# A change to a kernel

A Trainium2 kernel in raw Bass. Each change is traced through the code before it is run; then its result is given, and at the end why.

## The inputs

The reference program's inputs, by name, type and shape:

~~~text
x: float32 [6250, 128]
src: int32 [100000]
dst: int32 [100000]
edge_attr_32: float32 [100000, 32]
edge_weight: float32 [100000]
L0_gnn_W1: float32 [128, 128]
L0_gnn_b1: float32 [128]
L0_gnn_W2: float32 [128, 1]
L0_gnn_b2: float32 [1]
L0_gnn_W4: float32 [128, 128]
L0_gnn_b4: float32 [128]
L1_gnn_W0: float32 [128, 128]
L1_gnn_b0: float32 [128]
L1_gnn_W1: float32 [128, 128]
L1_gnn_b1: float32 [128]
L1_gnn_attention: float32 [2, 4, 32]
L1_gnn_scale: float32 [2, 4, 32]
L1_gnn_offset: float32 [2, 4, 32]
L2_gnn_Wq: float32 [128, 128]
L2_gnn_bq: float32 [128]
L2_gnn_Wk: float32 [128, 128]
L2_gnn_bk: float32 [128]
L2_gnn_Wv: float32 [128, 128]
L2_gnn_bv: float32 [128]
L2_gnn_We: float32 [32, 8]
L2_gnn_be: float32 [8]
L2_gnn_Wo: float32 [128, 128]
L2_gnn_bo: float32 [128]
L2_gnn_ln1_g: float32 [128]
L2_gnn_ln1_b: float32 [128]
L2_gnn_W1: float32 [128, 512]
L2_gnn_b1: float32 [512]
L2_gnn_W2: float32 [512, 128]
L2_gnn_b2: float32 [128]
L2_gnn_ln2_g: float32 [128]
L2_gnn_ln2_b: float32 [128]
L3_gnn_W1: float32 [128, 128]
L3_gnn_a_src1: float32 [4, 32]
L3_gnn_a_dst1: float32 [4, 32]
L3_gnn_b1: float32 [128]
L3_gnn_W2: float32 [128, 128]
L3_gnn_a_src2: float32 [4, 32]
L3_gnn_a_dst2: float32 [4, 32]
L3_gnn_b2: float32 [128]
~~~

## The kernel

This version passes the check below. Parts that the changes do not touch are left out, as marked.

~~~python
import concourse.bass as bass
from concourse import mybir
from contextlib import ExitStack
F32 = mybir.dt.float32
I32 = mybir.dt.int32
BF16 = mybir.dt.bfloat16
ALU = mybir.AluOpType
ACT = mybir.ActivationFunctionType
AX = mybir.AxisListType
N = 6250
E = 100000
D = 128
P = 128
# ... lines 14 to 20 left out
KB = 7
KG = NB // KB
# ... lines 23 to 28 left out
ZS = 3
ROW = 132
ITEM = 138
TURN = {0: 0, 2: 1, 3: 2, 4: 3}
# ... lines 33 to 35 left out
GW = [256, 136, 264, 136, 136]
VO = [128, 0, 128, 0, 0]
SW = [129, 136, 144, 136, 136]
ZW = [ROW, ROW, ROW, 4, 4]
GMAX, SMAX = max(GW), max(SW)
# ... lines 41 to 45 left out
    def __init__(self, sem, start=0):
        self.sem, self.count = sem, start
# ... lines 48 to 51 left out
def build(nc, a, out):
    with ExitStack() as ctx:
        def sb(name, shape, dt=F32):
            return ctx.enter_context(nc.sbuf_tensor(name, shape, dt))
        def sem(name):
            return ctx.enter_context(nc.semaphore(name))
        def dram(name, shape, dt=F32):
            return nc.dram_tensor(name, shape, dt, kind="Internal").ap()
        table = {p: dram(f"table{p}", [NP, GW[p]]) for p in TURN}
        dst_table = [dram(f"dst_table{p}", [NP, ZW[p]]) for p in range(5)]
# ... lines 62 to 71 left out
        rows = sb("rows", [P, 2 * B * GMAX])
# ... lines 73 to 76 left out
        X = sb("X", [P, NB, D])
        aux = sb("aux", [P, NB, 136])
        src = sb("src", [P, CH + 2 * B], I32)
        cont = sb("cont", [P, CH])
        digits = sb("digits", [P, CH])
        colf = sb("colf", [P, P])
        place = sb("place", [P, 2, B], I32)
        spot = sb("spot", [P, B])
        ew = sb("ew", [P, CH])
        bias = sb("bias", [P, len(BIAS), D])
        ident = sb("ident", [P, P])
        ones = sb("ones", [P, P])
        onesb = sb("onesb", [P, P], BF16)
        bias3 = sb("bias3", [P, 2 * D], BF16)
        bias3f = sb("bias3f", [P, 2 * D], BF16)
        lncol = sb("lncol", [P, 2])
        chains = [sb(f"chain{k}", [P, P]) for k in range(2)]
        fars = [sb(f"far{k}", [P, P]) for k in range(2)]
        WA = [sb(f"WA{p}", [P, 256 if p < 3 else 136]) for p in range(5)]
        Wv = sb("Wv", [P, D])
        Wo = sb("Wo", [P, D])
        W1 = sb("W1", [P, 4 * D])
        W2 = sb("W2", [P, 4, D])
        Web = sb("Web", [P, 32])
        beb = sb("beb", [P, 8])
        b2b = sb("b2b", [P, 1])
        b1c = sb("b1c", [P, 4])
        eps = sb("eps", [P, 2])
        attr = sb("attr", [P, 2, B * 32])
        idx = sb("idx", [P, 2, B], I32)
        cg = sb("cg", [P, 2, B])
        nf = sb("nf", [P, 8 * (B + 1) + 1])
        sc = sb("sc", [P, 8 * (B + 1)])
        fm = sb("fm", [P, 8 * (B + 1)])
        mx = sb("mx", [P, 8 * (B + 1)])
        df = sb("df", [P, 8 * (B + 1)])
        wt = sb("wt", [P, 2, B])
        nidx = sb("nidx", [P, 3, NB + KB], I32)
        indeg = sb("indeg", [P, NB])
        small = sb("small", [P, 12, 56])
        fixi = sb("fixi", [P, 4], I32)
        fixr = sb("fixr", [P, SMAX])
        fixm = sb("fixm", [P, 4, 8])
        fixk = sb("fixk", [P, 16])
        zrow = sb("zrow", [P, ROW])
# ... lines 122 to 127 stand in the diff
        t1 = rows[:, o + KB * P:o + 2 * KB * P].rearrange("p (b d) -> p b d", d=P)
        t2 = rows[:, o + 2 * KB * P:o + 3 * KB * P].rearrange("p (b d) -> p b d", d=P)
        o += 3 * KB * P
        zsts = [rows[:, o + k * KB * ROW:o + (k + 1) * KB * ROW] for k in range(ZS)]
        slim_at = 4 * KB * P
        x1s = [t2, rows[:, o:o + KB * P].rearrange("p (b d) -> p b d", d=P)]
        yq = rows[:, o + KB * P:o + 2 * KB * P].rearrange("p (b d) -> p b d", d=P)
        mixed = [t1, yq]
        dflat = dstf[:, :, :, :].rearrange("p s b d -> p (s b d)")
        hT = dflat[:, 0:4 * KB * P].rearrange("p (c n) -> p c n", c=4)
        sflat = small[:, :, :].rearrange("p a b -> p (a b)")
        halves = small[:, 7, 0:KB * 6].rearrange("p (b k) -> p b k", k=6)
        spreadv = small[:, 8, 0:KB * 2].rearrange("p (b k) -> p b k", k=2)
        ntile = B * P
        LB = CH // 7
        def hot(tile, at, w):
            half = B * w // 2
            return tile[:, at:at + half].bitcast(BF16).rearrange("p (b w) -> p b w", b=B)
        def hot_turned(tile, at, w):
            half = B * w // 2
            return tile[:, at:at + half].bitcast(BF16).rearrange("p (w b) -> p w b", b=B)
        dsti = ebuf[:, 0:CH].bitcast(I32)
        dstF = ebuf[:, CH:2 * CH]
        coli = ebuf[:, 2 * CH:2 * CH + P].bitcast(I32)
        nodei = ebuf[:, 2 * CH + P:2 * CH + P + NB].bitcast(I32)
        numbers_at = 2 * B * ITEM
        numbers = hot_turned(ebuf, numbers_at, P)
        hotS = hot_turned(ebuf, numbers_at + ntile // 2, P)
        hotSH = hot_turned(ebuf, 0, NB)
        early_hotS = [hotS, hot_turned(ebuf, 2240, P)]
        early_hotSH = [hotSH, hot_turned(ebuf, 2240 + ntile // 2, NB)]
        mark = ebuf[:, numbers_at + ntile // 2:numbers_at + ntile // 2 + CH]
        ex = df
        o = numbers_at + ntile
        tmpm = ebuf[:, o:o + P]
        tmp2 = ebuf[:, o + P:o + 2 * P]
        nodef = ebuf[:, o + 256:o + 256 + NB]
        cnt = ebuf[:, o + 306:o + 306 + NB]
        base = ebuf[:, o + 356:o + 356 + NB]
        incl = ebuf[:, o + 406:o + 406 + NB]
        has = ebuf[:, o + 456:o + 456 + NB]
        scr = ebuf[:, o + 506:o + 506 + NB]
        endf = ebuf[:, o + 556:o + 556 + NB]
        highi = dflat[:, 0:CH].bitcast(I32)
        highf = dflat[:, CH:2 * CH]
# ... lines 173 to 178 left out
        dhotL = [hot_turned(rows, s * ntile // 2, P) for s in range(2)]
        dhotH = [hot_turned(rows, ntile + s * (B * NB // 2), NB) for s in range(2)]
        o = ntile + B * NB
        dlowb = rows[:, o:o + CH // 2].bitcast(BF16)
        dhighb = rows[:, o + CH // 2:o + CH].bitcast(BF16)
        o += CH
        dcnt = rows[:, o:o + NB]
        dincl = rows[:, o + 64:o + 64 + NB]
        begf = rows[:, o + 128:o + 128 + NB]
        dends = rows[:, o + 192:o + 192 + NB]
        dhas = rows[:, o + 256:o + 256 + NB]
        dscr = rows[:, o + 320:o + 320 + NB]
# ... lines 191 to 194 left out
        o = 2 * B * GMAX - 5 * D
        parts3f = [rows[:, o + k * D:o + (k + 1) * D].bitcast(BF16) for k in range(3)]
        rest3f = rows[:, o + 3 * D:o + 5 * D]
        outer = dflat[:, 512:512 + 2 * ITEM].rearrange("p (e k) -> p e k", k=ITEM)
        cslast = [outer[:, e, ITEM - 1:ITEM] for e in range(2)]
        hotL = [hot_turned(rows, s * ntile // 2, P) for s in range(2)]
        same = [hot(rows, ntile + s * ntile // 2, P) for s in range(2)]
        hotH = [hot_turned(rows, 2 * ntile + s * (B * NB // 2), NB) for s in range(2)]
        o = 2 * ntile + B * NB
        picked = rows[:, o:o + B * NB].rearrange("p (b w) -> p b w", w=NB)
        o += B * NB
        lows = [hot(msg, s * ntile // 2, P) for s in range(2)]
        hotT = [sums[:, s * ntile:(s + 1) * ntile].rearrange("p (b w) -> p b w", b=B) for s in range(2)]
        aflat = attr[:, :, :].rearrange("p s k -> p (s k)")
        endT = aflat[0:NB, 0:P]
        cell = aflat[:, 0:CH].rearrange("p (w b) -> p w b", b=16)
        payload = ebuf[:, 0:2 * B * ITEM].rearrange("p (s b k) -> p s b k", s=2, b=B)
        srows = [rows[:, k * (B + 1) * ITEM:(k + 1) * (B + 1) * ITEM].rearrange("p (b k) -> p b k", k=ITEM) for k in range(3)]
        attrT = rows[:, 3 * (B + 1) * ITEM:3 * (B + 1) * ITEM + 512]
        exqs = [rows[:, 6760 + k * 64:6760 + k * 64 + 4 * (B + 1)] for k in range(2)]
        ssums = [sums[:, 0:B * 136], sums[:, B * 136:2 * B * 136], dflat[:, 1792:1792 + B * 136]]
        psA = ctx.enter_context(nc.psum_tensor("psA", [P, 4096], F32))
        psMf = psA[:, 0:2048]
        psM = psMf.rearrange("p (a b) -> p a b", b=512)
        psT = psA[:, 2048:3072]
        psX = psA[:, 3072:4096]
        msgp = psA[:, 0:B * max(FW)]
        gated = psA[:, 2 * D:(B + 2) * D]
        exq = psA[:, B * max(FW):B * max(FW) + 8 * (B + 1)]
        chain_msg = psA[:, 0:(B + 1) * 132]
        chain_gate = rows[:, 5120:5120 + (B + 1) * 132]
        chain_exq = psA[:, 2048:2048 + 4 * (B + 1)]
        held = psA[:, 2048:2048 + B * D].rearrange("p (b d) -> p b d", d=D)
        heldS = psA[:, 0:B * ROW].rearrange("p (b d) -> p b d", d=ROW)
        seen_at = 2048
        seenf = psA[:, seen_at:seen_at + CH]
        seen = seenf.rearrange("p (w b) -> p w b", b=16)
        earlier = psA[:, seen_at + CH:seen_at + CH + P]
        nodep = psA[:, seen_at + CH + P:seen_at + CH + P + 1]
        lowg = psA[:, seen_at + CH + P + 1:seen_at + CH + P + 1 + 7 * B]
        RANKS = [(0, 10, 3072), (10, B, 3584)]
        cells = psA[:, 3968:3968 + NB]
        dcells = psM[:, 3, 0:NB]
        AR = 11
        msg_at = [j * ROW for j in range(AR)] + [1536 + j * ROW for j in range(B - AR)]
        w2p = psA[:, 2048 + B * D:2048 + B * D + D]
        mm256 = psMf[:, 0:KB * 256].rearrange("p (b d) -> p b d", d=256)
        mmX = psX[:, 0:KB * D].rearrange("p (b d) -> p b d", d=D)
        mmO = psMf[:, 0:KB * D].rearrange("p (b d) -> p b d", d=D)
        mmH = psMf[:, 0:KB * D].rearrange("p (b d) -> p b d", d=D)
        mmA = psMf[:, KB * D:KB * (D + 8)].rearrange("p (b d) -> p b d", d=8)
        loaded_first = sem("loaded_first")
        loaded = sem("loaded")
        dst_in = sem("dst_in")
        src_in = sem("src_in")
# ... lines 250 to 255 stand in the diff
        dbase_asked = sem("dbase_asked")
        dbase_sums = sem("dbase_sums")
        attr_ready = sem("attr_ready")
        sort_open = sem("sort_open")
        payload_ready = sem("payload_ready")
        held_copied = sem("held_copied")
        ones_ready = sem("ones_ready")
        keys_in = sem("keys_in")
        sorted_landed = [sem(f"sorted_landed{k}") for k in range(3)]
        sorted_used = sem("sorted_used")
        pass_saved = [sem(f"pass_saved{k}") for k in range(3)]
        front_step = sem("front_step")
        gates_ready = sem("gates_ready")
        states_turned = sem("states_turned")
        weighed = sem("weighed")
        tail_scaled = sem("tail_scaled")
        zeroed = sem("zeroed")
        slim_zeroed = sem("slim_zeroed")
        zero_tile = sem("zero_tile")
        pool_const = sem("pool_const")
        consts = sem("consts")
        ends_ready = sem("ends_ready")
        endsT_ready = sem("endsT_ready")
        ends_copied = sem("ends_copied")
        ends_saved = sem("ends_saved")
        diag_ready = sem("diag_ready")
        diag_done = sem("diag_done")
        chains_ready = sem("chains_ready")
        first_ready = sem("first_ready")
        first_end = sem("first_end")
        index_ready = sem("index_ready")
        fix1_ready = sem("fix1_ready")
        keys_ready = sem("keys_ready")
        lowT_done = sem("lowT_done")
        lowT_copied = sem("lowT_copied")
        low_saved = sem("low_saved")
        hist_ready = sem("hist_ready")
        hist_used = sem("hist_used")
        base_asked = sem("base_asked")
        base_sums = sem("base_sums")
        base_ready = sem("base_ready")
        place_ready = sem("place_ready")
        sort_out = [sem(f"sort_out{s}") for s in range(2)]
        built = sem("built")
        prefix_done = sem("prefix_done")
# ... lines 301 to 318 left out
        dve_step = sem("dve_step")
# ... lines 320 to 367 left out
        n_mm = sem("n_mm")
# ... lines 369 to 373 left out
        tab_saved = sem("tab_saved")
        dtab_saved = sem("dtab_saved")
        scattered = [sem(f"scattered{k}") for k in range(ZS)]
# ... lines 377 to 383 left out
        def zslot(ph, g):
            if ph < 3:
                return zsts[g % ZS]
            return dflat[:, slim_at + g % ZS * KB * 4:slim_at + (g % ZS + 1) * KB * 4]
# ... lines 388 to 390 left out
        def scattered_at(ph, g):
            turns = -(-(KG - g % ZS) // ZS)
            return 16 * KB * (ph * turns + g // ZS + 1)
# ... lines 394 to 400 left out
        def _(sp):
# ... lines 402 to 478 left out
            for ph in range(6):
                if ph < 5:
                    for g in range(KG if ph else 0):
                        sp.wait_ge(n_stage, KG * ph + g + 1)
                        if ph != 1:
                            sp.dma_start(table[ph].rearrange("(b p) w -> p b w", p=P)[:, grp(g), :],
                                         stage[:, 0:KB * GW[ph]].rearrange("p (b w) -> p b w", b=KB)).then_inc(tab_saved, 16)
                        sp.dma_start(dst_table[ph].rearrange("(b p) w -> p b w", p=P)[:, grp(g), :],
                                     zslot(ph, g)[:, 0:KB * ZW[ph]].rearrange("p (b w) -> p b w", b=KB)).then_inc(dtab_saved, 16)
# ... lines 488 to 508 left out
                for g in range(KG - ZS, KG):
                    sp.wait_ge(scattered[g % ZS], scattered_at(ph, g))
                if ph == 0:
                    sp.wait_ge(diag_done, 1)
                if ZW[ph] == 4:
                    sp.dma_start(dflat[:, 0:CH * 4], view.rearrange("p c d -> p (c d)")).then_inc(slim_in, 16)
                if ZW[ph] == ROW:
# ... lines 516 to 539 left out
        def _(pool):
# ... lines 541 to 554 left out
            pool.affine_select(out=ident[:, :], in_=ident[:, :], compare_op=ALU.not_equal, fill=1.0, base=0,
                               pattern=[[-1, P]], channel_multiplier=1).then_inc(pool_const, 1)
            pool.affine_select(out=tmpm, in_=ones[:, :], compare_op=ALU.is_gt, fill=0.0, base=0,
                               pattern=[[1, P]], channel_multiplier=-1).then_inc(pool_const, 1)
            pool.affine_select(out=tmp2, in_=ones[:, :], compare_op=ALU.is_gt, fill=0.0, base=0,
                               pattern=[[-1, P]], channel_multiplier=1).then_inc(pool_const, 1)
            def scatter_edges():
                for g in range(NG):
                    s = g % 2
                    pool.wait_ge(payload_ready, g + 1)
                    pool.wait_ge(place_ready, g + 1)
                    for j in range(B):
                        pool.indirect_dma_start(by_src[:, :], bass.IndirectOffsetOnAxis(ap=place[:, s, j:j + 1], axis=0),
                                                payload[:, s, j, :], None).then_inc(sort_out[s], 16)
            def gather_sums(ph, g):
                w = SW[ph - 1]
                order = 2 if ph == 2 else 0
                if g >= NS:
                    pool.wait_ge(nrow_used, KG * (ph - 1) + g - NS + 1)
                for b in range(KB):
                    k = g * KB + b
                    pool.indirect_dma_start(nrows[g % NS][:, b * w:(b + 1) * w], None, states[ph - 1][:, :],
                                            bass.IndirectOffsetOnAxis(ap=nidx[:, order, k:k + 1], axis=0)).then_inc(nrow_in[g % NS], 16)
            def spread_rows(ph, g):
                pool.wait_ge(n_stage, KG * ph + g + 1)
                for b in range(KB):
                    k = g * KB + b
                    pool.indirect_dma_start(spread[ph][:, :], bass.IndirectOffsetOnAxis(ap=nidx[:, 1, k:k + 1], axis=0),
                                            zslot(ph, g)[:, b * ZW[ph]:(b + 1) * ZW[ph]], None,
                                            bounds_check=EP - 1, oob_is_err=False).then_inc(scattered[g % ZS], 16)
            for ph in range(6):
                if ph == 0:
                    pool.wait_ge(index_ready, 1)
                    pool.wait_ge(zeroed, 16 * NG)
                if ph == 1:
                    pool.wait_ge(empty_rows, 48)
                ahead = 4 if ph == 3 else 3
                for k in range(KG + ahead):
                    if ph and k < KG:
                        gather_sums(ph, k)
                    if ph < 5 and k >= ahead:
                        spread_rows(ph, k - ahead)
                if ph == 5:
                    continue
                if ph == 0:
                    pool.wait_ge(first_ready, 1)
# ... lines 601 to 607 stand in the diff
                    for g in range(KG - ZS, KG):
                        pool.wait_ge(scattered[g % ZS], scattered_at(ph, g))
                if ph == 1:
                    spreads_landed()
                    scatter_edges()
                    pool.wait_ge(firstsrc_ready, 1)
                    pool.wait_ge(ends1_saved, 16)
                    pool.indirect_dma_start(firstk[:, 0:1], None, ends_src[:, :],
                                            bass.IndirectOffsetOnAxis(ap=fixi[:, 2:3], axis=0)).then_inc(first1_end, 16)
                    pool.wait_ge(order_ready, 1)
# ... lines 618 to 624 stand in the diff
                            pool.wait_ge(idx_staged, g + (1 + TURN[ph] * (NG + 2)))
                            pool.wait_ge(rows_used, g + (1 + TURN[ph] * NG))
                            if g == 1 and ph < 3:
                                spreads_landed()
                            for j in range(B):
                                at = (s * B + j) * GW[ph]
                                pool.indirect_dma_start(rows[:, at:at + GW[ph]], None, table[ph][:, :],
                                                        bass.IndirectOffsetOnAxis(ap=idx[:, s, j:j + 1], axis=0)).then_inc(rows_landed[s], 16)
                    for s in range(2):
                        pool.wait_ge(sums_saved[s], 16 + 16 * IT * (TURN[ph] + 1))
                    pool.wait_ge(fix1_ready, 1)
                k = 2 if ph == 1 else 1
                pool.indirect_dma_start(fixr[:, 0:SW[ph]], None, states[ph][:, :],
                                        bass.IndirectOffsetOnAxis(ap=fixi[:, k:k + 1], axis=0)).then_inc(fix_in, 16)
                pool.wait_ge(fix_ready, ph + 1)
                pool.indirect_dma_start(states[ph][:, :], bass.IndirectOffsetOnAxis(ap=fixi[:, k:k + 1], axis=0),
                                        fixr[:, 0:SW[ph]], None).then_inc(fix_out, 16)
                pool.wait_ge(fix_out, 16 * (ph + 1))
        @block.tensor
        def _(pe):
            def turn(blocks, src_of):
                for b in range(blocks):
                    last = pe.transpose(psT[:, b * P:(b + 1) * P], src_of(b), ident[:, :])
                return last
            pe.wait_ge(pool_const, 8)
            pe.wait_ge(consts, 1)
            pe.matmul(dcells, ident[:, :], zrow[:, 0:NB], start=True, stop=True)
            pe.matmul(cells, ident[:, :], zrow[:, 0:NB], start=True, stop=True)
            for g in range(NG):
                s = g % 2
                pe.wait_ge(dhist_ready, g + 1)
                for j in range(B):
                    m = pe.matmul(dcells, dhotL[s][:, :, j], dhotH[s][:, :, j], start=False, stop=True, skip_group_check=True)
                m.then_inc(dhist_used, 1)
            pe.matmul(dcells, ident[:, :], zrow[:, 0:NB], start=False, stop=True, skip_group_check=True).then_inc(dhist_done, 1)
            pe.wait_ge(dbase_asked, 1)
            pe.matmul(psX[:, 0:NB], tmpm, dcnt, start=True, stop=True)
            pe.matmul(psX[:, 64:64 + NB], ones[:, :], dcnt, start=True, stop=True).then_inc(dbase_sums, 1)
            pe.wait_ge(ends_ready, 1)
            pe.transpose(psX[0:NB, 128:128 + P], dends, ident[:, :]).then_inc(endsT_ready, 1)
            pe.wait_ge(keys_ready, 1)
            for b in range(7):
                m = pe.transpose(psT[0:LB, b * P:(b + 1) * P], lowf[:, b * LB:(b + 1) * LB], ident[:, :])
            m.then_inc(lowT_done, 1)
            pe.wait_ge(loaded_first, 16 * FIRST_LOADS)
# ... lines 670 to 815 left out
                            for q in range(4):
                                w = P if q < 3 else 64
                                m = pe.transpose(psT[0:w, q * P:(q + 1) * P], attr[:, s, q * P:q * P + w], ident[:, :])
                            m.then_inc(attr_turned, 1)
                            pe.wait_ge(attr_copied, g + 2)
                            pe.wait_ge(ebias_kept, g + 1)
                            for q in range(4):
                                w = P if q < 3 else 64
                                m = pe.matmul(psX[:, q * 32:q * 32 + w // 4], attrT[0:w, q * P:(q + 1) * P], Web[0:w, 0:w // 4],
                                              start=True, stop=True)
                            m.then_inc(ebias_done, 1)
                H, F, d1 = HEADS[ph], FW[ph], HD1[ph]
                last = sums[:, (B + B - 1) * SW[ph]:2 * B * SW[ph]]
                pe.wait_ge(sums_ready, NG * (ph + 1))
                if ph == 0:
                    pe.matmul(psX[:, 0:F], chains[0][:, :], last[:, 0:F], start=True, stop=True).then_inc(st_carry, 1)
                    source_bases()
                    continue
                pe.wait_ge(st_diag, ph)
                for k in range(H // 4):
                    m = pe.matmul(psM[:, k, :], ones[:, :], dflat[:, k * 512:(k + 1) * 512], start=True, stop=True)
                m.then_inc(st_max, 1)
                pe.wait_ge(st_exp, ph)
                for h in range(H):
                    m = pe.transpose(psM[:, 2 + h // 4, h % 4 * P:(h % 4 + 1) * P], dflat[:, 1024 + h * P:1024 + (h + 1) * P], ident[:, :])
                m.then_inc(st_turn, 1)
                pe.wait_ge(st_copy, ph)
                for h in range(H):
                    m = pe.matmul(psX[:, h * d1:(h + 1) * d1], dflat[:, 2048 + h * P:2048 + (h + 1) * P],
                                  last[:, h * d1:(h + 1) * d1], start=True, stop=True)
                m.then_inc(st_carry, 1)
        @block.scalar
        def _(act):
            n = [0]
            def load_first(dst_ap, src_ap):
                act.dma_start(dst_ap, src_ap).then_inc(loaded_first, 16)
            def load_bias(how, name):
                how(bias[:, bb(name), :], a[name].rearrange("(o d) -> o d", o=1).to_broadcast([P, D]))
            act.wait_ge(zero_tile, 5)
            act.wait_ge(dst_in, 48)
            load_first(WA[0][:, 0:D], a["L0_gnn_W1"])
            load_first(WA[0][:, D:2 * D], a["L0_gnn_W4"])
            load_bias(load_first, "L0_gnn_b1")
            load_bias(load_first, "L0_gnn_b4")
            load_first(X[:, 0:NB - 1, :], a["x"][0:(NB - 1) * P, :].rearrange("(b p) d -> p b d", p=P))
            load_first(X[0:ROWS, NB - 1, :], a["x"][(NB - 1) * P:N, :])
# ... lines 862 to 870 stand in the diff
                act.wait_ge(lowT_done, 1)
                act.activation(lowT[:, 0:4, :].rearrange("r b c -> r (b c)"), psT[0:LB, 0:512], ACT.Copy)
                act.activation(lowT[:, 4:7, :].rearrange("r b c -> r (b c)"), psT[0:LB, 512:7 * P], ACT.Copy).then_inc(lowT_copied, 1)
            def source_ends():
                act.wait_ge(ends1_T, 1)
                act.wait_ge(ends_saved, 16)
                act.activation(endT, psT[0:NB, 0:P], ACT.Copy).then_inc(ends1_copied, 1)
            def payloads():
                act.wait_ge(ones_ready, 1)
                act.wait_ge(ew_in, 48)
                act.wait_ge(src_in, 48)
                for g in range(NG):
                    s, ce = g % 2, slice(g * B, (g + 1) * B)
                    act.wait_ge(dst_used, 2 + NG + g + 1)
                    if g >= 2:
                        act.wait_ge(sort_out[s], 16 * B * (g // 2))
                    act.activation(payload[:, s, :, 0:ROW].rearrange("p b (h d) -> p b h d", d=33)[:, :, :, 0:32],
                                   heldS[:, :, 0:D].rearrange("p b (h d) -> p b h d", d=32), ACT.Copy)
                    act.activation(payload[:, s, :, ROW:ROW + 4], heldS[:, :, D:ROW], ACT.Copy).then_inc(held_copied, 1)
                    act.activation(payload[:, s, :, ITEM - 2], ew[:, ce], ACT.Copy)
                    act.activation(payload[:, s, :, ITEM - 1], src[:, ce], ACT.Copy).then_inc(payload_ready, 1)
            def sorted_pass():
                n = 4 * (B + 1)
                def exponentials(g):
                    act.wait_ge(scores_ready, NG + g + 1)
                    act.activation(exqs[g % 2], df[:, 0:n], ACT.Exp).then_inc(weights_ready, 1)
                def scale_tail(g):
                    act.wait_ge(weighed, g + 1)
                    for j in range(AR, B):
                        for h in range(4):
                            w = h * (B + 1) + j + 1
                            m = act.activation(psA[:, msg_at[j] + 33 * h:msg_at[j] + 33 * (h + 1)], srows[g % 3][:, j + 1, 33 * h:33 * (h + 1)],
                                               ACT.Copy, scale=exqs[g % 2][:, w:w + 1])
                    m.then_inc(tail_scaled, 1)
                exponentials(0)
                for g in range(NG):
                    scale_tail(g)
                    act.wait_ge(attr_turned, g + 3)
                    act.activation(attrT[:, 0:3 * P], psT[:, 0:3 * P], ACT.Copy)
                    act.activation(attrT[0:64, 3 * P:4 * P], psT[0:64, 3 * P:4 * P], ACT.Copy).then_inc(attr_copied, 1)
                    if g < NG - 1:
                        exponentials(g + 1)
                    act.wait_ge(sums_ready, NG + g + 1)
                    act.dma_start(states[1][0:EP, :].rearrange("(p c) w -> p c w", c=CH)[:, g * B:(g + 1) * B, :].rearrange("p b w -> p (b w)"),
                                  ssums[g % 3]).then_inc(pass_saved[g % 3], 16)
            low_digits()
            t = Steps(n_t)
            aq = Steps(n_act)
            ff = Steps(n_ff)
            for ph in range(6):
                def turned(how=ACT.Copy):
                    t.add()
                    act.wait_ge(n_t, t.value())
                    act.activation(xT[:, 0:512], psT[:, 0:512], how)
                    act.activation(xT[:, 512:KB * P], psT[:, 512:KB * P], how).then_inc(n_xT, 1)
                def exponentials(g):
                    act.wait_ge(exp_asked, KG * (ph - 4) + g + 1)
                    act.activation(small[:, 4 - 2 * (g % 2), 0:56], small[:, 3 - 3 * (g % 2), 0:56], ACT.Exp).then_inc(exp_done, 1)
                def call(o_ap, i_ap, f, **kw):
                    aq.add()
                    act.wait_ge(n_act, aq.value())
                    act.activation(o_ap, i_ap, f, **kw).then_inc(n_actd, 1)
                def root(k, n, e):
                    if n == KB:
                        call(small[:, k, 0:n], spreadv[:, :, 1], ACT.Sqrt, scale=1.0, bias=eps[:, e:e + 1])
                    else:
                        call(small[:, k, 0:n], small[:, k, 0:n], ACT.Sqrt, scale=n / (KB * D), bias=eps[:, e:e + 1])
                def centre(k, tile, done):
                    act.wait_ge(n_norm, k + 1)
                    for b in range(KB):
                        m = act.activation(tile[:, b, :], tile[:, b, :], ACT.Identity, scale=small[:, 10, b:b + 1], bias=small[:, 9, b:b + 1])
                    m.then_inc(done, 1)
                def inner(k):
                    root(1, KB, 0)
                    centre(2 * KG + max(2 * k - 1, 0), x1s[k % 2], x1_ready)
                def outer_second(k):
                    root(1, KB, 0)
                    centre(2 * KG + 2 * k + 2 - int(k == KG - 1), yq, y_ready)
                def evict(g):
                    act.wait_ge(n_mm, KG + g + 1)
# ... lines 951 to 957 stand in the diff
                    act.activation(msg[:, 0:KB * D].rearrange("p (b d) -> p b d", d=D), mm256[:, :, 0:D], ACT.Relu).then_inc(n_evict, 1)
                def normed(g):
                    act.wait_ge(n_norm, KG * 4 + g + 1)
                    for b in range(KB):
                        m = act.activation(X[:, g * KB + b, :], mixed[g % 2][:, b, :], ACT.Identity, scale=small[:, 10, b:b + 1], bias=small[:, 9, b:b + 1])
                    m.then_inc(n_stage, 1)
                def features(g):
                    if ph == 1:
                        root(1, KB, 0)
                        centre(g, t1, n_x)
                    if ph == 2:
                        root(1, 28, 1)
                        root(1, KB, 0)
                        centre(KG + g, t1, n_x)
                    if ph == 4:
                        turned(ACT.Relu)
                        if g < KG - 1:
                            exponentials(g + 1)
                        act.wait_ge(n_stage, KG * ph + g + 1)
                        act.activation(aux[:, grp(g), 0:D], mm256[:, :, 0:D], ACT.Copy).then_inc(own_kept, 1)
                    if ph == 5:
                        if g:
                            normed(g - 1)
                        if g < KG - 1:
                            exponentials(g + 1)
                        root(1, KB, 0)
                    if ph in (0, 1, 2):
                        turned()
                    if ph in (1, 2):
                        act.activation(X[:, grp(g), :], t1[:, :, 0:D], ACT.Copy).then_inc(n_kept, 1)
                def keep(g):
                    turned()
                    act.activation(X[:, grp(g), :], yq, ACT.Copy).then_inc(n_kept, 1)
                if ph == 3:
                    turned()
                    inner(0)
                    for k in range(KG):
                        turned()
                        for i in range(8):
                            ff.add()
                            act.wait_ge(n_ff, ff.value())
                            act.activation(hT[:, i // 2, i % 2 * 448:(i % 2 + 1) * 448], psM[:, 2 + i % 2, 0:448], ACT.Gelu,
                                           scale=1.0, bias=b1c[:, i // 2:i // 2 + 1]).then_inc(n_gelu, 1)
                        if k < KG - 1:
                            turned()
                        if k:
# ... lines 1004 to 1031 left out
                else:
                    act.wait_ge(rows_used, 2 + TURN[ph] * NG)
# ... lines 1034 to 1042 left out
                for it in range(IT if ph != 1 else 0):
                    for s in range(2):
                        g = it * 2 + s
                        act.wait_ge(scores_ready, g + (1 + ph * NG))
                        if ph == 0:
                            act.activation(ex[:, s * B:(s + 1) * B], ex[:, s * B:(s + 1) * B], ACT.Exp, scale=-1.0, bias=b2b[:, 0:1]).then_inc(gate_ready, 1)
                            act.wait_ge(weights_ready, g + 1)
                            for j in range(B):
                                at = (s * B + j) * GW[0] + D
                                m = act.activation(gated[:, j * D:(j + 1) * D], rows[:, at:at + D], ACT.Copy, scale=wt[:, s, j:j + 1])
# ... lines 1053 to 1055 left out
                        else:
                            n = H * (B + 1)
                            act.activation((chain_exq if ph >= 3 else exq)[:, 0:n], df[:, 0:n], ACT.Exp).then_inc(weights_ready, 1)
                            act.wait_ge(sums_saved[s], it * 16 + (16 + 16 * IT * TURN[ph]))
# ... lines 1060 to 1067 left out
                        act.wait_ge(rows_used, g + (3 + TURN[ph] * NG))
# ... lines 1069 to 1075 left out
                        if ph:
                            act.wait_ge(next_ready, g + 1 + TURN[ph] * NG - NG)
# ... lines 1078 to 1091 left out
        def _(dve):
# ... lines 1093 to 1511 left out
            for ph in range(6):
                if ph < 5:
                    st4 = stage[:, 0:KB * GW[ph]].rearrange("p (b w) -> p b w", b=KB)
# ... lines 1515 to 1517 left out
                    elif ph == 2:
                        link(dve.memset(h4(st4[:, :, D:GW[2]], 8)[:, :, :, 16:17], 1.0))
                    elif ph > 2:
                        link(dve.memset(h4(st4[:, :, 0:132], 4)[:, :, :, 32:33], 1.0))
# ... lines 1522 to 1586 left out
                        dve.wait_ge(nrow_in[g % NS], nrow_at(ph, g))
                        R = nrows[g % NS][:, 0:KB * SW[ph - 1]].rearrange("p (b w) -> p b w", b=KB)
                    if ph == 1:
                        link(tt(f1, Xg, R[:, :, D:D + 1].to_broadcast([P, KB, D]), ALU.mult))
                        tell(tt(f1, f1, R[:, :, 0:D], ALU.subtract), usd)
                        link(tt(f1, f1, Ag, ALU.add))
                        centre(f1)
                    if ph == 2:
                        Rh = h4(R[:, :, 0:F], 4)
                        link(ts(sm(2, 4), Rh[:, :, :, 32], 1e-10, ALU.max))
                        link(dve.reciprocal(sm(2, 4), sm(2, 4)))
                        tell(tt(h4(f1, 4), Rh[:, :, :, 0:32], sm(2, 4).unsqueeze(3).to_broadcast([P, KB, 4, 32]), ALU.mult), usd)
                        norm(f1, f2, 4, f1)
                        link(tt(f1, f1, bcol("scale0"), ALU.mult))
                        link(tt(f1, f1, Ag, ALU.add))
                        link(tt(f1, f1, Xg, ALU.add))
                        centre(f1)
                    if ph in (4, 5):
                        Rh = h4(R[:, :, 0:F], 4)
                        both = small[:, 4 - 2 * (g % 2), 0:56]
                        e1 = both[:, 0:28].rearrange("p (b h) -> p b h", h=4)
                        e2 = both[:, 28:56].rearrange("p (b h) -> p b h", h=4)
                        mix = f1 if ph == 4 else mixed[g % 2]
                        dve.wait_ge(exp_done, KG * (ph - 4) + g + 1)
                        link(tt(sm(6, 4), Rh[:, :, :, 32], e1, ALU.mult))
                        link(tt(sm(6, 4), sm(6, 4), e2, ALU.add))
                        link(dve.reciprocal(sm(6, 4), sm(6, 4)))
                        pair = both.rearrange("p (k c) -> p k c", k=2)
                        link(tt(pair, pair, small[:, 6, 0:28].unsqueeze(1).to_broadcast([P, 2, 28]), ALU.mult))
                        if ph == 5 and g >= 2:
                            dve.wait_ge(n_stage, KG * 5 + g - 1)
                        tell(tt(h4(mix, 4), Rh[:, :, :, 0:32], e1.unsqueeze(3).to_broadcast([P, KB, 4, 32]), ALU.mult), usd)
                        if ph == 5 and g:
                            take_spread()
                        link(tt(h4(f2, 4), h4(Ag, 4), e2.unsqueeze(3).to_broadcast([P, KB, 4, 32]), ALU.mult))
                        link(tt(mix, mix, f2, ALU.add))
                        if ph == 4:
                            tell(tt(mix, mix, bcol("L3_gnn_b1"), ALU.add), x)
                        else:
                            link(tt(mix, mix, bcol("L3_gnn_b2"), ALU.add))
                        if g < KG - 1:
                            ask_exponentials(g + 1)
                        if ph == 5:
                            link(stt(mix, mix, 0.0, Xg, ALU.max, ALU.add))
                            ask_spread(mix)
                def tables(g):
# ... lines 1633 to 1644 stand in the diff
                    scores = mmA if ph == 3 else mm256[:, :, D:D + 8]
                    m2 = mm256[:, :, D:2 * D]
                    if ph == 0:
                        link(cp(st4[:, :, 0:D], m1))
                        link(cp(st4[:, :, D:2 * D], X[:, grp(g), :]))
                        link(tt(Ag, m2, bcol("L0_gnn_b4"), ALU.add))
                        spread_free()
                        tell(tt(z3[:, :, 0:D], m1, bcol("L0_gnn_b1"), ALU.add), stg)
                        link(tt(Ag, Ag, indeg[:, grp(g)].unsqueeze(2).to_broadcast([P, KB, D]), ALU.mult))
                        link(tt(Ag, Ag, X[:, grp(g), :], ALU.add))
                    if ph == 1:
                        link(tt(f2, z3[:, :, 0:D], bcol("att"), ALU.mult))
                        link(red(sm(2, 4), h4(f2, 4)))
                        tell(stt(z3[:, :, D:ROW], sm(2, 4), 0.2, sm(2, 4), ALU.mult, ALU.max), stg)
                        norm(f3, f2, 4, f3)
                        link(tt(f3, f3, bcol("scale1"), ALU.mult))
                        tell(tt(Ag, f3, bcol("offset1"), ALU.add), opn)
                    if ph == 2:
                        link(tt(st4[:, :, 0:D], m1, bcol("L2_gnn_bq"), ALU.add))
                        link(tt(h4(st4[:, :, D:GW[2]], 8)[:, :, :, 0:16], h4(mmX, 8), h4(bcol("L2_gnn_bv"), 8), ALU.add))
                        spread_free()
                        tell(tt(z3[:, :, 0:D], m2, bcol("L2_gnn_bk"), ALU.add), stg)
                    if ph in (3, 4):
                        link(cp(h4(st4[:, :, 0:132], 4)[:, :, :, 0:32], h4(m1, 4)))
                        if ph == 3:
                            link(cp(Ag, m1))
                        link(cp(st4[:, :, 132:136], scores[:, :, 0:4]))
                        spread_free()
                        link(cp(z3, scores[:, :, 4:8]))
                        link(tt(sm(2, 4), st4[:, :, 132:136], z3, ALU.add))
                        tell(stt(aux[:, grp(g), D:D + 4], sm(2, 4), 0.2, sm(2, 4), ALU.mult, ALU.max), stg)
                if ph == 3:
                    head(0)
                    inner(0)
                    head(1)
                    for k in range(KG):
                        if k:
                            outer_first(k - 1)
                        if k >= 2:
                            tables(k - 2)
                        if k:
                            outer_second(k - 1)
                        if k < KG - 1:
                            inner(k + 1)
                        if k < KG - 2:
                            head(k + 2)
# ... lines 1691 to 1736 left out
                if ZW[ph] == 4:
# ... lines 1738 to 1744 left out
                if ph != 1:
                    for s in range(2):
                        dve.wait_ge(sums_saved[s], 16 + 16 * IT * TURN[ph])
# ... lines 1748 to 1751 left out
                    link(dve.memset(held[:, B - 1, :], 0.0)) if ZW[ph] == ROW else None
# ... lines 1753 to 1756 left out
                ru = Steps(rows_used, 2 + NG * TURN.get(ph, 0))
# ... lines 1758 to 1761 left out
                wide = int(ZW[ph] == ROW)
# ... lines 1763 to 1792 left out
                def turn(it, last):
                    for s in range(2):
                        g = it * 2 + s
                        ahead = not (last and s)
                        G3 = rows[:, s * B * GW[ph]:(s + 1) * B * GW[ph]].rearrange("p (b w) -> p b w", b=B)
# ... lines 1798 to 1800 left out
                        dve.wait_ge(rows_landed[s], it * (16 * B) + (16 * B + TURN[ph] * IT * 16 * B))
# ... lines 1802 to 1813 left out
                        else:
# ... lines 1815 to 1822 left out
                            if g:
                                dve.wait_ge(next_ready, g + (TURN[ph] - 1) * NG)
# ... lines 1825 to 1830 left out
                            dve.wait_ge(sums_saved[s], it * 16 + (16 + 16 * IT * TURN[ph]))
# ... lines 1832 to 1895 left out
                if ph > 1:
                    dve.wait_ge(next_ready, TURN[ph] * NG)
# ... lines 1898 to 1950 left out
~~~

## The check

Each version is built for the chip and then run in the instruction-level simulator with its race detector on. The run must end, and the outputs must be finite and agree with the reference within bounds. A version can fail by a data race, a semaphore race, a deadlock, NaN or inf, wrong values, a read of memory that it has not written, or a refusal by the build. The simulator fills memory that was never written with NaN and refuses most reads of bytes that still belong to an earlier tile.

## Change 1, to the kernel above

~~~diff
--- before.py
+++ after.py
@@ -122,6 +122,7 @@
         chunkf = sb("chunkf", [P, 3])
         firstk = chunkf[:, 2:3]
         stage = rows[:, 0:KB * GMAX]
+        first_stage = [stage, rows[:, KB * (GMAX + 2 * P):KB * (GMAX + 4 * P)]]
         nrows = [sums[:, k * KB * SMAX:(k + 1) * KB * SMAX] for k in range(NS)]
         o = KB * GMAX
         xT = rows[:, o:o + KB * P]
@@ -250,6 +251,8 @@
         ew_in = sem("ew_in")
         zeros_ready = sem("zeros_ready")
         rest_cleared = sem("rest_cleared")
+        tab_first = [sem(f"tab_first{k}") for k in range(2)]
+        dtab_first = [sem(f"dtab_first{k}") for k in range(ZS)]
         dhist_ready = sem("dhist_ready")
         dhist_used = sem("dhist_used")
         dhist_done = sem("dhist_done")
@@ -601,7 +604,11 @@
                     pool.wait_ge(ends_saved, 16)
                     pool.indirect_dma_start(firstk[:, 0:1], None, ends[:, :],
                                             bass.IndirectOffsetOnAxis(ap=fixi[:, 1:2], axis=0)).then_inc(first_end, 16)
-                pool.wait_ge(dtab_saved, 16 * KG * (ph + 1))
+                if ph == 0:
+                    for k in range(ZS):
+                        pool.wait_ge(dtab_first[k], 16 * -(-(KG - k) // ZS))
+                else:
+                    pool.wait_ge(dtab_saved, 16 * KG * ph)
                 pool.indirect_dma_start(zrow[:, 0:ZW[ph]], None, dst_table[ph][:, :],
                                         bass.IndirectOffsetOnAxis(ap=fixi[:, 0:1], axis=0)).then_inc(zfirst_in, 16)
                 def spreads_landed():
@@ -618,7 +625,11 @@
                     for k in range(3):
                         pool.wait_ge(pass_saved[k], 16 * -(-(NG - k) // 3))
                 else:
-                    pool.wait_ge(tab_saved, 16 * KG * (TURN[ph] + 1))
+                    if ph == 0:
+                        for k in range(2):
+                            pool.wait_ge(tab_first[k], 16 * -(-(KG - k) // 2))
+                    else:
+                        pool.wait_ge(tab_saved, 16 * KG * TURN[ph])
                     for it in range(IT):
                         for s in range(2):
                             g = it * 2 + s
@@ -862,9 +873,9 @@
             def save_first_tables(g):
                 act.wait_ge(n_stage, g + 1)
                 act.dma_start(table[0].rearrange("(b p) w -> p b w", p=P)[:, grp(g), :],
-                              stage[:, 0:KB * GW[0]].rearrange("p (b w) -> p b w", b=KB)).then_inc(tab_saved, 16)
+                              first_stage[g % 2][:, 0:KB * GW[0]].rearrange("p (b w) -> p b w", b=KB)).then_inc(tab_first[g % 2], 16)
                 act.dma_start(dst_table[0].rearrange("(b p) w -> p b w", p=P)[:, grp(g), :],
-                              zslot(0, g)[:, 0:KB * ZW[0]].rearrange("p (b w) -> p b w", b=KB)).then_inc(dtab_saved, 16)
+                              zslot(0, g)[:, 0:KB * ZW[0]].rearrange("p (b w) -> p b w", b=KB)).then_inc(dtab_first[g % ZS], 16)
             act.wait_ge(endsT_ready, 1)
             act.activation(endT, psX[0:NB, 128:128 + P], ACT.Copy).then_inc(ends_copied, 1)
             def low_digits():
@@ -951,7 +962,7 @@
                     z3 = zslot(1, g)[:, 0:KB * ROW].rearrange("p (b w) -> p b w", b=KB)
                     if g:
                         act.wait_ge(n_open, g)
-                        act.wait_ge(dtab_saved, 16 * (KG + g))
+                        act.wait_ge(dtab_saved, 16 * g)
                     if g >= ZS:
                         act.wait_ge(scattered[g % ZS], scattered_at(1, g - ZS))
                     act.activation(z3[:, :, 0:D], mm256[:, :, D:2 * D], ACT.Relu)
@@ -1633,12 +1644,20 @@
                     Ag = aux[:, grp(g), 0:D]
                     mm.add()
                     dve.wait_ge(n_evict, g + 1) if ph == 1 else dve.wait_ge(n_mm, mm.value())
-                    if g and ph != 1:
-                        dve.wait_ge(tab_saved, 16 * (KG * TURN[ph] + g))
+                    if ph == 0:
+                        st4 = first_stage[g % 2][:, 0:KB * GW[0]].rearrange("p (b w) -> p b w", b=KB)
+                        if g >= 2:
+                            dve.wait_ge(tab_first[g % 2], 16 * (g // 2))
+                    else:
+                        st4 = stage[:, 0:KB * GW[ph]].rearrange("p (b w) -> p b w", b=KB)
+                        if g and ph != 1:
+                            dve.wait_ge(tab_saved, 16 * (KG * (TURN[ph] - 1) + g))
                     z3 = zslot(ph, g)[:, 0:KB * ZW[ph]].rearrange("p (b w) -> p b w", b=KB)
                     def spread_free():
-                        if g:
-                            dve.wait_ge(dtab_saved, 16 * (KG * ph + g))
+                        if ph == 0 and g >= ZS:
+                            dve.wait_ge(dtab_first[g % ZS], 16 * (g // ZS))
+                        if ph and g:
+                            dve.wait_ge(dtab_saved, 16 * (KG * (ph - 1) + g))
                         if g >= ZS:
                             dve.wait_ge(scattered[g % ZS], scattered_at(ph, g - ZS))
                     m1 = mmH if ph == 3 else mm256[:, :, 0:D]
~~~

### Trace

1. The diff, hunk by hunk:
 - `first_stage` adds a second staging view over `rows`.
 - Semaphores `tab_first[0..1]` and `dtab_first[0..2]` are added.
 - Pool, before the `zrow` gather: phase 0 waits on `dtab_first`, other phases on `dtab_saved` at `16 * KG * ph`.
 - Pool, before the row gathers: phase 0 waits on `tab_first`, others on `tab_saved` at `16 * KG * TURN[ph]`.
 - Act, `save_first_tables`: the table source becomes `first_stage[g % 2]`, and both increments move to the new semaphores.
 - Act, phase 1 `evict`: the `dtab_saved` threshold drops by 16*KG.
 - DVE, `tables`: phase 0 takes `st4` from `first_stage` and waits only from g = 2. `spread_free` waits on `dtab_first` only from g = 3. The other phases have thresholds lowered by one phase.

2. Sizes. N = 6250 over 128 partitions gives NB = 49, and KB = 7 gives KG = 7. `cell` splits CH by 16 into NB columns, which suits CH = 784. `chain_msg` with (B+1)*132 inside the 2048 columns below `chain_exq` allows B up to 14, and 784 = 56*14. So `rows` has 2*14*264 = 7392 columns. Only this upper bound rests on B; the offsets below do not.

3. Semaphore totals. `tab_first[0]` gets g = 0, 2, 4, 6, which is 64; the Pool waits for 16*ceil(7/2) = 64. `tab_first[1]` gets g = 1, 3, 5, which is 48; the wait is 16*ceil(6/2) = 48. `dtab_first[0]` gets g = 0, 3, 6 (48), `[1]` gets 1, 4 (32), `[2]` gets 2, 5 (32); the waits are 48, 32, 32. These agree.

4. Later phases. `dtab_saved` now starts with phase 1 on SP: seven stores make 112, and the Pool's wait at ph = 1 is 16*7*1 = 112. At ph = 4 it is 448 after four phases of seven. `tab_saved` skips phase 1: ph = 2 reaches 112 = 16*7*TURN[2], ph = 3 reaches 224, ph = 4 reaches 336. DVE at ph = 2, g = 3 waits for 16*(0+3) = 48. Act in phase 1 at g = 3 waits for 48, three SP stores. None of these deadlocks. SP lines 488 to 508 are left out, so any threshold there cannot be tested.

5. Names. `tables` now assigns `st4` locally, and both branches assign it, so no use finds it unbound. The phase 2 to 4 memsets outside write the ones into the same `stage` region that the local view names. Phase 0 writes both halves, `0:D` and `D:2*D`, so all 256 columns per block are written.

6. Where does the second buffer lie? `o = KB * GMAX` = 1848. `xT` is 1848:2744, `t1` is 2744:3640, `t2` is 3640:4536. Then `o += 3 * KB * P` gives 4536, and `zsts[k]` is 4536+924k: slot 0 is 4536:5460, slot 1 is 5460:6384, slot 2 is 6384:7308. `first_stage[1]` starts at KB*(264+256) = 3640 and ends at KB*(264+512) = 5432. It holds 1792 columns, exactly 7*256, but `t2` gives only 896 of them. The remaining 4536:5432 belong to `zsts[0]`. No printed line moves `o` in between; the numbering runs on from 127 to the `t1` line.

7. Is `zsts[0]` live when `first_stage[1]` is written? `zslot(0, g)` returns `zsts[g % ZS]` for ph < 3. At g = 0, DVE writes `z3[:, :, 0:D]` into 4536:5460 and signals `n_stage`. Act then waits `n_stage` >= 1 and issues the store of `zslot(0, 0)` with `dtab_first[0]`. The Pool issues `spread_rows(0, 0)`, seven indirect DMAs reading the same slot with `scattered[0]`.

8. DVE at g = 1: the wait is on `n_mm`, then `st4 = first_stage[1]`. `if g >= 2` is false, so no DMA wait. The writes are `cp(st4[:, :, 0:D], m1)` and `cp(st4[:, :, D:2 * D], X...)`. Block 3 occupies 4408:4664, and blocks 4 to 6 occupy 4664:5432, so both copies write inside slot 0.

9. Could something else order them? `spread_free()` comes after both copies, and at g = 1 both its tests, `g >= ZS`, are false. `dtab_first[0]` is first awaited by DVE at g = 3, and `scattered[0]` likewise at g = 3. The `n_mm` path follows matmuls; the lines leading to it are partly left out, but nothing printed makes it wait for a phase 0 store or spread to complete. The Trainium skill on DMA says the ordering available to a kernel author is the full completion semaphore; issuing the store from Act therefore does not order its read. The Pool spread also follows its own waits on `index_ready` and `zeroed` and may start much later. DVE writes and these DMA reads are unordered.

10. The old code at g = 1 wrote only `stage`, 0:1848, so slot 0 was left alone and its reads were released before g = 3. The overlap is therefore new.

11. Middle and last trips. At g = 3, st4 is again `first_stage[1]` and z3 is `zsts[0]` in the same trip. The copies land first, then `tell(tt(z3[:, :, 0:D], ...))` overwrites parts of 4536:5432 before `n_stage` permits the table store. `table[0]` for blocks 3 to 6 of group 3 would be damaged even on an ordered schedule. At g = 5 the writes to 3640:5432 follow `tab_first[1]` >= 32, but group 3's store and spread out of slot 0 are not awaited. At g = 6 DVE uses `stage`, and its z3 in slot 0 can overwrite group 5's table data while that store reads it.

12. Weighing. Semaphore arithmetic closes. The buffer overlap gives a race already between trip 0 and trip 1: DVE copies into columns that the `dst_table[0]` store and the slot 0 spread still read. Wrong values follow from g = 3 too, but they would show only in the final comparison. The forecast is a data race reported first.

Verdict before the run: it fails with a data race (chance of passing: 3 in 100).

### Result

The version failed with a data race.

~~~text
RaceCondition: Single-core race (core 0)
WRITE(rows) without proper synchronization with prior op READ(rows) that updates dtab_first0 to 16, but this WRITE only waited on dtab_first0 >= 0. The prior op is SDMA packets on HWDGE queue of Activation (qActDynamicHW) engines 0,1,2,3,4,5,6,7,8,9,10,11,12,13,14,15 (#7 on engine 0).
Prior Instruction I-22162 : ACT DMACopy out=[dt.float32@dst_table0_set:[[132, 128], [16896, 7], [1, 132]]] in=[dt.float32@rows_set+4536:[[7392, 128], [132, 7], [1, 132]]] queue=qActDynamicHW mode=Copy oob_is_err=True cce_op=AluOpType.bypass single_packet=False ant_dge_precooked=True  update:S[dtab_first0]+=16
Current Instruction I-28037 : DVE TensorScalarPtr wait:S[n_mm]>=2 out=[dt.float32@rows_set+3640:[[7392, 128], [256, 7], [1, 128]]] in=[dt.float32@psA_set:[[4096, 128], [256, 7], [1, 128]], 1] op0=AluOpType.mult reverse0=False op1=AluOpType.bypass reverse1=False apply_transpose=False is_tensor_scalar_addr=False is_scalar_tensor_tensor=False is_tensor_tensor_scan=False negate_second_output=False  update:S[dve_step]++1
~~~

## Trying a fix

Steps 6 to 9 found it: the DVE write at `rows`+3640 is trip 1's copy into `first_stage[1]`; the unfinished read at +4536, signalling `dtab_first0`, is trip 0's `zsts[0]` store. The second buffer must end at 4536; `t1` plus `t2`, 2744:4536, supply exactly 1792 columns.

~~~diff
--- before.py
+++ after.py
@@ -123,5 +123,5 @@
         firstk = chunkf[:, 2:3]
         stage = rows[:, 0:KB * GMAX]
-        first_stage = [stage, rows[:, KB * (GMAX + 2 * P):KB * (GMAX + 4 * P)]]
+        first_stage = [stage, rows[:, KB * (GMAX + P):KB * (GMAX + 3 * P)]]
         nrows = [sums[:, k * KB * SMAX:(k + 1) * KB * SMAX] for k in range(NS)]
         o = KB * GMAX
~~~

The buffer now starts where `xT` ends and stops where `zsts[0]` begins, so table copies and slot traffic no longer share columns, at g = 1, 3 and 5 alike. Printed phase 0 lines use neither `t1` nor `t2`. The new risk is 2744:3640, which held `dhighb` through `dscr`; a left-out line may still need one of them, though likely all are finished by then. The semaphore totals already close, so a pass is favoured. Chance of passing: 84 in 100.

The patched version passed the check.

The run bears out that the phase 0 table copies can use 2744:4536. The patched version was not run on a chip. The patch cures the fault and gives up nothing: the change's double buffering and waits stay. "must end at 4536" is too strict: any free 1792 columns would do. "`dhighb` through `dscr`" omits the tail of `dlowb`, 2744:2870. That all these were finished was a guess at left-out lines.

## Why change 1 failed

A DVE write has to be ordered, by its own wait or through a chain of waits, after the end of every earlier DMA that reads its columns; the DMA's full completion count shows that end. The message shows one case of that rule, and the Trainium skill's DMA page agrees. Before the change the table copies stayed in `stage`, below column 1848, clear of every spread slot. A chip would be harmed (not run): at g = 3 `z3` overwrites the new table rows before `n_stage` releases their store, whatever the timing.

The trace in hindsight. The trace's forecast was right. Steps 6 to 9 decided it, and they hold.

Step 10 is false where it says "The old code at g = 1 wrote only `stage`, 0:1848". It also wrote `z3` in `zsts[1]`, 5460 to 6384, and `Ag` in `aux`; slot 0 was still untouched, so the finding stands.

Step 11's second fault has the same cause, and the patched version lacks it. Step 4 left the SP waits among the left-out lines open; the patched version passes with the same semaphore counts. Step 9 left open whether the matmul path orders the pair, and the failing run shows that it does not.

To carry over. When a second buffer is carved out of a shared tensor by column arithmetic, compute its start and end against every neighbouring view, and check that the waits before each write through one view, taken together, cover the DMA reads of every view that it overlaps. Where two overlapping views must hold data at the same time, no wait helps, and one of them has to move.
